# A change to a kernel

A Trainium2 kernel in raw Bass. Each change is traced through the code before it is run; then its result is given, and at the end why.

## The inputs

From the reference program:

~~~python
kernel_name = 'mk_macaron_d2_jaxref_r8_5faf2a'
~~~

The reference program's inputs, by name, type and shape:

~~~text
L0_attn_x: float32 [4, 512, 128]
L0_attn_W_DQ: float32 [128, 32]
L0_attn_W_UQ: float32 [32, 128]
L0_attn_W_QR: float32 [32, 64]
L0_attn_W_DKV: float32 [128, 32]
L0_attn_W_UK: float32 [32, 128]
L0_attn_W_UV: float32 [32, 128]
L0_attn_W_KR: float32 [128, 4]
L0_attn_W_O: float32 [128, 128]
L0_ffn_router_w: float32 [128, 8]
L0_ffn_expert_bias: float32 [8]
L0_ffn_w1: float32 [8, 128, 128]
L0_ffn_w2: float32 [8, 128, 128]
L0_ffn_w3: float32 [8, 128, 128]
L0_ffn_sw1: float32 [128, 128]
L0_ffn_sw2: float32 [128, 128]
L0_ffn_sw3: float32 [128, 128]
L1_attn_gate_W: float32 [1152, 128]
L1_attn_value_W: float32 [128, 128]
L1_attn_gamma: float32 [128]
L1_attn_beta: float32 [128]
L1_ffn_W_in: float32 [2040, 128]
L1_ffn_b_in: float32 [2040]
L1_ffn_W_out: float32 [128, 2040]
~~~

## The kernel

This version passes the check below. Parts that the changes do not touch are left out, as marked.

~~~python
from contextlib import ExitStack
import numpy as np
import concourse.bass as bass
from concourse import mybir
F32 = mybir.dt.float32
F32R = mybir.dt.float32r
BF16 = mybir.dt.bfloat16
ALU = mybir.AluOpType
ACT = mybir.ActivationFunctionType
AX = mybir.AxisListType
P = 128
NB = 4
L = 512
TT = L // P
NE = 8
NX = NE + 1
NH = 16
NPAIR = NH // 2
DL = 32
DH, DR = 8, 4
# ... lines 21 to 26 left out
QK_SCALE = float(1.0 / np.sqrt(np.float32(DH + DR)))
P_LOW = float(np.exp(-80.0 * QK_SCALE))
P_HIGH = float(np.exp(80.0 * QK_SCALE))
N_PHASES = 6
PHASES = ("moe0", "attn", "moe1", "tree0", "mix", "tree1")
# ... lines 32 to 35 left out
def shape_constants():
    ident = np.eye(P, dtype=np.float32)
    sel = np.zeros((P, NE, P), np.float32)
# ... lines 39 to 41 left out
    before = np.broadcast_to(np.tril(np.ones((NE, NE), np.float32), -1).reshape(1, -1), (P, NE * NE))
    path = np.zeros((P, P), np.float32)
    limit = np.zeros((P, 2), np.float32)
    row = {n: r for r, n in enumerate(inner_order())}
    for i in range(P):
        m, weight, rights = 127 + i, 1.0, 0.0
        while m > 0:
            parent = (m - 1) // 2
            right = m == 2 * parent + 2
            path[row[parent], i] = -weight if right else weight
            rights += weight if right else 0.0
            m = parent
            if row[m] == i:
                weight = 8.0
        limit[i] = 7.5 - rights, 0.5 - rights
    inv = np.float32(10000.0) ** (-np.arange(0, DR, 2, dtype=np.float32) / np.float32(DR))
    ang = np.arange(L, dtype=np.float32)[:, None] * inv.astype(np.float32)
    cos = np.repeat(np.cos(ang).astype(np.float32), 2, axis=1).T
# ... lines 60 to 71 stand in the diff
    out = {}
    out["x"] = g["L0_attn_x"]
    up = np.zeros((P, NX, 2, P), f)
    down = np.zeros((P, NX, P), f)
    up[:, 0, 0], up[:, 0, 1], down[:, 0] = g["L0_ffn_sw1"], g["L0_ffn_sw3"], g["L0_ffn_sw2"]
    up[:, 1:, 0] = g["L0_ffn_w1"].transpose(1, 0, 2)
    up[:, 1:, 1] = g["L0_ffn_w3"].transpose(1, 0, 2)
    down[:, 1:] = g["L0_ffn_w2"].transpose(1, 0, 2)
    out["up"], out["down"] = up.reshape(P, -1), down.reshape(P, -1)
    router = np.zeros((P, P), f)
    router[:, :NE] = g["L0_ffn_router_w"]
    out["router"] = router
    out["ebias"] = np.tile(g["L0_ffn_expert_bias"][None, :], (P, 1))
# ... lines 85 to 88 left out
    aw = np.zeros((P, 9, P), f)
    aw[:DL, 0], aw[:DL, 4] = g["L0_attn_W_DQ"].T, g["L0_attn_W_DKV"].T
    aw[:DL, 1], aw[:DL, 5], aw[:DL, 6] = uq, uk, g["L0_attn_W_UV"]
    for c, dims in enumerate(([0, 1, 2, 3], swap)):
        aw[:DL, 2 + c, :P // 2] = qr[:, :, dims].transpose(0, 2, 1).reshape(DL, P // 2)
        aw[:, 7 + c, P // 2:] = np.repeat(g["L0_attn_W_KR"][:, dims], NH, axis=1)
# ... lines 95 to 99 left out
    tin = np.zeros((P, TREES, 2, P), f)
    tout = np.zeros((P, TREES, 2, P), f)
    tb = np.zeros((P, TREES, 2), f)
# ... lines 103 to 108 left out
    mw = np.zeros((P, 10, P), f)
# ... lines 110 to 112 left out
    out["gb"] = np.tile(np.concatenate([g["L1_attn_gamma"], g["L1_attn_beta"]])[None, :], (P, 1))
    for name, a in shape_constants():
        out[name] = a
    return {k: np.ascontiguousarray(v) for k, v in out.items()}
def macaron(nc, d, out, n_phases=6):
    with ExitStack() as ctx:
        def sb(name, shape, dt=F32):
            return ctx.enter_context(nc.sbuf_tensor(name, shape, dt))
        def sem(name):
            return ctx.enter_context(nc.semaphore(name))
        X = sb("X", [P, NB * TT, P])
        xhi = sb("xhi", [P, NB * L], F32R)
        xlo = sb("xlo", [P, NB * L], F32R)
        xn = sb("xn", [P, TT, P])
        stats = sb("stats", [P, TT, 6])
        mv = sb("mv", [P, TT, 2])
        veps = sb("veps", [P, TT])
        rstd = sb("rstd", [P, TT])
        mhalf = sb("mhalf", [P, TT])
        yT = sb("yT", [P, L])
        UP_A, UP_B = slice(0, 4 * P), slice(4 * P, NX * 2 * P)
        ident = sb("ident_s", [P, P])
        before = sb("before_s", [P, NE, NE])
# ... lines 136 to 142 stand in the diff
        down = sb("down_s", [P, NX, P])
        wo = sb("wo_s", [P, P])
        up_hi = sb("up_hi", [P, NX * 2, P], F32R)
        up_lo = sb("up_lo", [P, NX * 2, P], F32R)
        raw_r = sb("raw_r", [P, P])
        router_hi = sb("router_hi", [P, P], F32R)
        router_lo = sb("router_lo", [P, P], F32R)
        sel = sb("sel_s", [P, NE, P], F32R)
        attw_hi = sb("attw_hi", [P, 5, P], F32R)
        attw_lo = sb("attw_lo", [P, 5, P], F32R)
        tin = sb("tin_s", [P, 2, NCH * P], F32R)
        tin_hi, tin_lo = (tin[:, i, :].rearrange("p (a b) -> p a b", a=NCH) for i in range(2))
        path = sb("path_s", [P, P], BF16)
# ... lines 156 to 161 left out
        pb = work[:].rearrange("p (a w) -> p a w", a=4)
        def rows(at, n):
            return work[:, at * L:(at + n) * L].rearrange("p (a l) -> p a l", a=n)
# ... lines 165 to 182 left out
        QS = sb("QS", [P, NPAIR, L], F32R)
        KS = sb("KS", [P, NPAIR, L], F32R)
        avT = sb("avT", [P, L])
        rden = sb("rden", [P, TT, 4])
        att = sb("att", [P, TT, NH, DH])
        attT = yT
# ... lines 189 to 194 left out
        bank = ctx.enter_context(nc.psum_tensor("bank", [P, 8, L], F32))
# ... lines 196 to 206 left out
        s_late = sem("late_consts_loaded")
        s_out = sem("out_stored")
        x_new = sem("x_new")
        ln_stat, ln_agg, ln_eps, ln_rstd, ln_xn = (sem("ln_" + k) for k in ("stat", "agg", "eps", "rstd", "xn"))
        xn_ps, x_hi_ready, x_lo_ready = sem("xn_transposed"), sem("x_hi_ready"), sem("x_lo_ready")
        y_sb, y_ps = sem("y_in_sbuf"), sem("y_token_major")
        w_hi = {k: sem(k + "_hi_ready") for k in ("up", "attw")}
        w_ready = {k: sem(k + "_split") for k in ("up", "router", "sel", "attw", "tin", "mixw", "path", "tout")}
        setup_v, setup_p = sem("vector_setup"), sem("pool_setup")
        S = {}
        for ph in PHASES:
            kind = ph[:-1] if ph[-1].isdigit() else ph
            names = {
# ... lines 220 to 226 stand in the diff
            }[kind]
            S[ph] = {n: sem(f"{ph}_{n}") for n in names}
        def phases():
            for p, name in enumerate(PHASES[:n_phases]):
                yield p, name
        def wait_apart(eng, s, value):
            eng.wait_ge(s, value)
            eng.nop(nofuse=True)
        def over_batches(p, body):
            more = p < n_phases - 1
            for b in range(NB):
                body(b, b == NB - 1, b == 0 or more)
        def summed(p, b):
# ... lines 240 to 252 left out
        def _(sp):
            def load_x(b):
                sp.dma_start(X[:, TT * b:TT * (b + 1), :], d["x"][b].rearrange("(c p) d -> p c d", p=P)).then_inc(s_x[b], 16)
            load_x(0)
            sp.dma_start(ident[:], d["ident"]).then_inc(s_const, 16)
            sp.dma_start(raw_r[:], d["router"]).then_inc(s_moe, 16)
            sp.dma_start(raw[:, UP_A], d["up"][:, UP_A]).then_inc(s_up[0], 16)
            load_x(1)
            sp.dma_start(before[:].rearrange("p a b -> p (a b)"), d["before"]).then_inc(s_moe, 16)
            sp.dma_start(ebias[:], d["ebias"]).then_inc(s_moe, 16)
            sp.dma_start(sel_raw, d["sel"]).then_inc(s_moe, 16)
            sp.dma_start(raw[:, UP_B], d["up"][:, UP_B]).then_inc(s_up[1], 16)
            sp.dma_start(down[:].rearrange("p a b -> p (a b)"), d["down"]).then_inc(s_down, 16)
            load_x(2)
# ... lines 267 to 273 stand in the diff
            sp.dma_start(attw_raw, d["attw"]).then_inc(s_raw["attw"], 16)
            def rows_out(b):
                for tiles, rows, done in (((q_hi, q_lo), q_rows, "q_lo"), ((k_hi, k_lo), k_rows, "k_lo")):
                    sp.wait_ge(S["attn"][done], b + 1)
                    for x in range(2):
                        sp.dma_start(rows[b % 2, x, 0:DH].rearrange("d h l -> (d h) l"), tiles[x].bitcast(F32)).then_inc(s_rows, 16)
                sp.wait_ge(S["attn"]["rot_lo"], b + 1)
                for x, tile in enumerate((r_hi, r_lo[:])):
                    for half, rows in enumerate((q_rows, k_rows)):
                        sp.dma_start(rows[b % 2, x, DH:DH + DR].rearrange("d h l -> (d h) l"),
                                     tile[64 * half:64 * half + 64, :].bitcast(F32)).then_inc(s_rows, 16)
            def slots_in(b, half):
                sp.wait_ge(s_rows, 128 * (b + 1))
                if b:
                    sp.wait_ge(S["attn"]["scores"], 2 * (NPAIR * (b - 1) + 4 * half + 4))
                s4, n = slice(4 * half, 4 * half + 4), DH + DR
                for j in range(2):
                    q, k = (rows[b % 2].rearrange("x d (j s) l -> j (x d) s l", j=2)[j][:, s4, :] for rows in (q_rows, k_rows))
                    r = 64 * j
                    for dst, src in ((QS[r:r + 2 * n, s4, :], q), (QS[r + 2 * n:r + 3 * n, s4, :], q[0:n]),
                                     (KS[r:r + n, s4, :], k[0:n]), (KS[r + n:r + 3 * n, s4, :], k)):
                        sp.dma_start(dst.bitcast(F32), src).then_inc(s_slots[half], 16)
# ... lines 296 to 312 left out
        def _(pool):
            def rstd_of(n):
                pool.wait_ge(ln_eps, n + 1)
                nc.gpsimd.tensor_tensor(rstd[:], veps[:], mhalf[:], ALU.pow).then_inc(ln_rstd, 1)
# ... lines 317 to 321 left out
            rstd_of(0)
            rstd_of(1)
# ... lines 324 to 327 left out
            rstd_of(2)
# ... lines 329 to 333 left out
            def rotated(b):
                s = S["attn"]
                pool.wait_ge(s["rope_cos"], b + 1)
                pool.wait_ge(s["rope_sin"], b + 1)
                nc.gpsimd.tensor_tensor(lgT[:], ck_x[:], lgT[:], ALU.add).then_inc(s["rot"], 1)
                pool.wait_ge(s["rot_hi"], b + 1)
                pool.wait_ge(s_rows, 128 * b)
                nc.gpsimd.tensor_tensor(r_lo[:], lgT[:], r_hi.bitcast(F32), ALU.subtract).then_inc(s["rot_lo"], 1)
            for p, ph in phases():
                s = S[ph]
                if ph == "moe0":
                    rstd_of(NB * (p + 1) - 1)
                    pool.wait_ge(s_late, 128)
                    nc.gpsimd.tensor_copy(path[:], path_raw).then_inc(w_ready["path"], 1)
                    if p < n_phases - 1:
                        for b in range(1, NB):
# ... lines 350 to 360 stand in the diff
                        if b == 0:
                            return
                        pool.wait_ge(S["mix"]["l_eps"], b)
                        nc.gpsimd.tensor_tensor(rstd[:], veps[:], mhalf[:], ALU.pow).then_inc(S["mix"]["l_rstd"], 1)
                    def body(b, last, renorm):
                        pool.wait_ge(s["v_wrap"], b + 1)
                        for i, g in enumerate((2, 5, 8)):
                            if i == 1:
                                mixture_rstd(b)
                            pool.wait_ge(s["gate"], 9 * b + g + 1)
                            pool.wait_ge(s["summed"], at_least(6 * b + 2 * i - 4))
                            sh = PADV + SHIFTS[g]
                            nc.gpsimd.tensor_tensor(prod_p[:, i, :], act_s[:, g % 3, :], vpad[:, sh:sh + L], ALU.mult).then_inc(s["prod_p"], 1)
                        if renorm:
                            rstd_of(NB * (p + 1) + b - 1)
                    over_batches(p, body)
                else:
                    if ph.startswith("tree"):
                        def body(b, last, renorm):
                            for t in range(TREES):
                                if t == 1 and after_mix(p, b):
                                    mixture_rstd(NB)
                                if t == (1 if b == 0 and not after_mix(p, b) else 3):
                                    if renorm:
                                        rstd_of(NB * (p + 1) + b - 1)
                                for i in (2 * t, 2 * t + 1):
                                    pool.wait_ge(s["h_hi"], NCH * b + i + 1)
                                    pool.wait_ge(s["outp"], at_least(NCH * b + i - 3))
                                    nc.gpsimd.tensor_tensor(node_lo[i % 4], h_s[:, i % 4, :], node_hi[i % 4].bitcast(F32),
                                                            ALU.subtract).then_inc(s["h_lo"], 1)
                        over_batches(p, body)
                        continue
                    rstd_of(NB * (p + 1) - 1)
                    if ph == "moe1":
# ... lines 395 to 398 left out
                        if p < n_phases - 1:
                            rstd_of(NB * (p + 1))
                        pool.wait_ge(s_raw["mixw"], 16)
                        split_weights("mixw", mix_hi[:], mix_lo[:], raw[:, 0:10 * P].rearrange("p (a b) -> p a b", a=10))
                        if p < n_phases - 1:
                            for b in range(2, NB):
                                rstd_of(NB * (p + 1) + b - 1)
        @block.scalar
        def _(act):
# ... lines 408 to 452 left out
            for p, ph in phases():
                s = S[ph]
                n0 = NB * (p + 1)
                if ph.startswith("moe"):
                    ahead = p + 1 == A and p < n_phases - 1
                    def body(b, last, renorm):
                        first = b == 0
                        tail_copy(p, b)
                        for i in range(NX):
                            act.wait_ge(s["gate_ps"], NX * b + i + 1)
                            act.wait_ge(s["h"], NX * b + max(i - 1, 0))
                            nc.scalar.activation(act_s[:, i % 2, :], bank[:, i % 2, :], ACT.Silu).then_inc(s["silu"], 1)
                            if first and i == 0:
                                if p == 0:
                                    weights_T(s, 0)
                                    up_high(1, UP_B)
                            if first and i in (1, 3) and p == 0:
                                x_high((i + 1) // 2, (i + 1) // 2)
                            if i == 5 and renorm:
                                x_high(n0 + b - 1, before_of(b))
                            if not last:
                                if i == 2:
                                    router_logits(s, b + 1)
                                if i == 4:
                                    router_exp(s, b + 1)
                                if i == 8:
                                    weights_T(s, b + 1)
                                if ahead and b == NB - 2 and i in (5, 7):
                                    attw_high((i - 5) // 2)
                            elif ahead:
                                if i == 1:
                                    queries_high(0, psR)
                                if i == 2:
                                    keys_high(0, psR)
                                if i == 5:
                                    rot_high(0)
# ... lines 489 to 493 left out
                    over_batches(p, body)
                elif ph == "attn":
                    def av_copy(i):
                        act.wait_ge(s["av"], i + 1)
                        act.wait_ge(s["avt_ps"], i)
                        copy(avT[:], bank[:, psR, :]).then_inc(s["avT"], 1)
                    def att_copy(b):
                        act.wait_ge(s["att_ps"], b + 1)
                        copy(attT[:], bank[:, psH, :]).then_inc(s["attT"], 1)
                    def exp(b, pr, part):
                        act.wait_ge(s["av"], at_least(4 * b + pr // 2 - 1))
                        act.wait_ge(s["scores"], 2 * (NPAIR * b + pr) + part + 1)
                        banks = slice(0, 2) if part == 0 else slice(2, 5)
                        nc.scalar.activation(pb[:, pr % 4, banks.start * L:banks.stop * L], bank[:, banks, :].rearrange("p a l -> p (a l)"),
                                             ACT.Exp, scale=QK_SCALE).then_inc(s["exp"], 1)
                    def body(b, last, renorm):
                        first = b == 0
                        for pr in range(NPAIR):
                            exp(b, pr, 0)
                            if pr == 3 and not first:
                                att_copy(b - 1)
                            exp(b, pr, 1)
                            if pr == 0 and not last:
                                queries_high(b + 1)
                            if pr == 1 and not last:
                                keys_high(b + 1)
                            if pr == 4 and not last:
                                rot_high(b + 1)
                            if last and p < n_phases - 1:
                                if pr == 2:
                                    router_logits(S["moe1"], 0, psH)
                                if pr == 3:
                                    router_exp(S["moe1"], 0)
                                if pr == 7:
                                    weights_T(S["moe1"], 0, psH)
                            if pr == 7 and renorm:
                                x_high(n0 + b - 1, before_of(b), psH)
                            if pr == 1:
                                act.wait_ge(s["v_ps"], b + 1)
                                act.wait_ge(s["av"], 4 * b)
                                copy(v_aug[:, :, :, 0:DH], bank[:, psH, :].rearrange("p (t h e) -> p t h e", t=TT, h=NH)).then_inc(s["v_sb"], 1)
                            if pr % 2 == 1 and not (first and pr == 1):
                                av_copy(4 * b + (pr - 1) // 2 - 1)
# ... lines 537 to 539 left out
                    over_batches(p, body)
                    av_copy(4 * NB - 1)
                    att_copy(NB - 1)
                elif ph.startswith("tree"):
                    def body(b, last, renorm):
                        first = b == 0
                        if first:
                            tail_copy(p, b)
                        for i in range(NCH):
                            act.wait_ge(s["logit_ps"], NCH * b + i + 1)
                            act.wait_ge(s["mask"], at_least(NCH * b + i - 3))
                            nc.scalar.activation(act_s[:, i % 4, :], bank[:, i % 4, :], ACT.Silu,
                                                 bias=tb[:, i:i + 1]).then_inc(s["silu"], 1)
                            if i > 1:
                                node_high(b, i - 2)
                            elif not first:
                                node_high(b - 1, NCH - 2 + i)
                            if i == 0 and after_mix(p, b):
                                x_high(n0 - 2, NB - 2)
                            if i == 3 and not first:
                                tail_copy(p, b)
                            if i == 11 and renorm:
                                x_high(n0 + b - 1, before_of(b))
                    def node_high(b, i):
                        act.wait_ge(s["mask"], NCH * b + i + 1)
# ... lines 565 to 568 left out
                    over_batches(p, body)
                    for i in (NCH - 2, NCH - 1):
                        node_high(NB - 1, i)
                elif ph == "mix":
                    def body(b, last, renorm):
                        first = b == 0
                        if first:
                            tail_copy(p, b)
                        act.wait_ge(s["v_ps"], b + 1)
                        act.wait_ge(s["prod_v"], 6 * b)
                        act.wait_ge(s["prod_p"], 3 * b)
                        copy(vpad[:, PADV:PADV + L], bank[:, psO, :]).then_inc(s["v_sb"], 1)
                        act.wait_ge(s["v_sb"], b + 1)
                        copy(vpad[:, 0:PADV], vpad[:, L:L + PADV])
                        copy(vpad[:, L + PADV:], vpad[:, PADV:2 * PADV]).then_inc(s["v_wrap"], 1)
                        for g in range(9):
                            act.wait_ge(s["gate_ps"], 9 * b + g + 1)
                            if g >= 3:
                                if g % 3 == 2:
                                    act.wait_ge(s["prod_p"], 3 * b + (g - 3) // 3 + 1)
                                else:
                                    act.wait_ge(s["prod_v"], 6 * b + 2 * ((g - 3) // 3) + (g - 3) % 3 + 1)
                            else:
                                act.wait_ge(s["prod_p"], 3 * b)
                                act.wait_ge(s["prod_v"], 6 * b)
                            nc.scalar.activation(act_s[:, g % 3, :], bank[:, g % 3, :], ACT.Sigmoid).then_inc(s["gate"], 1)
                            if g == 2 and not first:
                                tail_copy(p, b)
                            if g == 3 and not first:
                                x_high(n0 + b - 2, before_of(b + NB - 1))
                    over_batches(p, body)
                    act.wait_ge(s["prod_v"], 6 * NB)
                    act.wait_ge(s["prod_p"], 3 * NB)
            if PHASES[n_phases - 1] not in ("attn", "mix"):
                last = S[PHASES[n_phases - 1]]
                done, count = (last["down"], NX * NB) if "down" in last else (last["outp"], NCH * NB)
                y_copy(NB * (n_phases + 1) - 1, done, count)
        @block.vector
        def _(dve):
# ... lines 608 to 618 left out
            def normalised(n, b):
                dve.wait_ge(ln_rstd, n + 1)
                dve.wait_ge(xn_ps, n)
                for c in range(TT):
                    i = V.tensor_scalar(xn[:, c, :].rearrange("p (o d) -> p o d", o=1), X[:, bass.ds(b * TT + c, 1), :], mv[:, c, 0:1], rstd[:, c:c + 1],
                                        ALU.subtract, ALU.mult)
# ... lines 625 to 647 left out
            def mixture_norm(lb):
                m = S["mix"]
                dve.wait_ge(m["l_rstd"], lb + 1)
                for c in range(TT):
                    i = V.tensor_scalar(ln2[:, c, :], yT[:, c * P:(c + 1) * P], mv[:, c, 0:1], rstd[:, c:c + 1],
                                        ALU.subtract, ALU.mult)
                i.then_inc(y_ps, 1)
                dve.wait_ge(y_ps, NB * (PHASES.index("mix")) + lb + 1)
                V.tensor_tensor(ln2[:], ln2[:], gb[:, 0, :].unsqueeze(1).to_broadcast([P, TT, P]), ALU.mult).then_inc(m["l_g"], 1)
                dve.wait_ge(m["l_g"], 2 * lb + 1)
                V.tensor_tensor(ln2[:], ln2[:], gb[:, 1, :].unsqueeze(1).to_broadcast([P, TT, P]), ALU.add).then_inc(m["l_g"], 1)
# ... lines 659 to 682 left out
            def router_1(sM, b, bk):
# ... lines 684 to 689 left out
                V.tensor_tensor(rt[:, 1], rt[:, 0], rsum[:, 0, :].unsqueeze(2).to_broadcast([P, TT, NE]), ALU.subtract).then_inc(sM["r_exp_in"], 1)
            def router_2(sM, b, part):
                c = KR * b + 2
                k = [(0, 4, 6)[part]]
                def step(ins):
                    ins.then_inc(sM["r_chain"], 1)
                    k[0] += 1
                    dve.wait_ge(sM["r_chain"], c + k[0])
                mine = rt[:, 4].unsqueeze(3).to_broadcast([P, TT, NE, NE])
                theirs = rt[:, 4].unsqueeze(2).to_broadcast([P, TT, NE, NE])
                if part == 0:
# ... lines 701 to 703 left out
                    step(V.tensor_tensor(rt[:, 3], rt[:, 2], rsum[:, 2, :].unsqueeze(2).to_broadcast([P, TT, NE]), ALU.mult))
                    step(V.tensor_tensor(rt[:, 4], rt[:, 3], ebias[:].unsqueeze(1).to_broadcast([P, TT, NE]), ALU.add))
                    return
                if part == 1:
                    V.tensor_tensor(rcmp[:, 0], theirs, mine, ALU.is_gt)
                    step(V.tensor_tensor(rcmp[:, 1], theirs, mine, ALU.is_equal))
                    step(V.tensor_tensor(rcmp[:, 1], rcmp[:, 1], before[:].unsqueeze(1).to_broadcast([P, TT, NE, NE]), ALU.mult))
# ... lines 711 to 713 left out
                step(V.scalar_tensor_tensor(rt[:, 6], rt[:, 5], 2.0, rt[:, 3], ALU.is_lt, ALU.mult))
# ... lines 715 to 731 left out
            def roped(b, part, bk=psT):
                if b == 0 and part == 0:
                    dve.wait_ge(s_late, 128)
                dve.wait_ge(S["attn"]["prep_ps"], 4 * b + 3 + part)
                dve.wait_ge(S["attn"]["rot_lo"], b)
                name = ("rope_cos", "rope_sin")[part]
                V.tensor_tensor((ck_x, lgT)[part][:], bank[:, bk, :], (rope_cos, rope_sin)[part][:], ALU.mult).then_inc(S["attn"][name], 1)
            for p, ph in phases():
                s = S[ph]
                n0 = NB * (p + 1)
                if ph.startswith("moe"):
                    ahead = p + 1 == A and p < n_phases - 1
                    def body(b, last, renorm):
                        first = b == 0
                        for i in range(NX):
# ... lines 747 to 765 left out
                            if not last:
# ... lines 767 to 783 left out
                            if i:
                                dve.wait_ge(s["bc_ps"], NE * b + i)
                                V.tensor_tensor(a, a, bank[:, psG, :], ALU.mult).then_inc(s["sg"], 1)
                                dve.wait_ge(s["sg"], NE * b + i)
                            dve.wait_ge(s["up_ps"], j + 1)
                            V.tensor_tensor(h_s[:, i % 2, :], a, bank[:, 2 + i % 2, :], ALU.mult).then_inc(s["h"], 1)
                    if p == 0:
# ... lines 791 to 793 left out
                        dve.wait_ge(s_moe, 64)
                        V.tensor_copy(router_hi[:], raw_r[:]).then_inc(setup_v, 1)
                        dve.wait_ge(setup_v, 1)
                        V.tensor_tensor(router_lo[:], raw_r[:], router_hi[:].bitcast(F32), ALU.subtract).then_inc(w_ready["router"], 1)
                        x_low(0, 0)
                        up_low(0, UP_A)
                        V.tensor_copy(sel[:].rearrange("p a b -> p (a b)"), sel_raw).then_inc(w_ready["sel"], 1)
                        router_1(s, 0, psR)
                        dve.wait_ge(s_x[1], 16)
                        normalise(1, 1)
                        dve.wait_ge(setup_p, 4)
                        for part in range(3):
                            router_2(s, 0, part)
                    over_batches(p, body)
# ... lines 808 to 822 stand in the diff
                        V.reciprocal(rden[:], o[:, :, :, DH]).then_inc(s["rden"], 1)
                        dve.wait_ge(s["rden"], i + 1)
                        V.tensor_tensor(att[:, :, 4 * g:4 * g + 4, :], o[:, :, :, 0:DH],
                                        rden[:].unsqueeze(3).to_broadcast([P, TT, 4, DH]), ALU.mult).then_inc(s["att"], 1)
                    def body(b, last, renorm):
                        first = b == 0
                        for pr in range(NPAIR):
                            if pr in (4, 6) or pr in (0, 2) and not first:
                                heads(4 * b + (pr - 4) // 2, (pr // 2 + 2) % 4)
                            clip(b, pr, 0)
                            if not last:
                                if pr == 0:
                                    queries_low(b + 1)
                                if pr == 1:
                                    keys_low(b + 1)
                                if pr in (2, 3):
                                    roped(b + 1, pr - 2)
                            if pr == 5:
                                tail_add(p, b, renorm, psH)
                            if pr == 6 and renorm:
                                normalised(n0 + b - 1, before_of(b))
                            if last and p < n_phases - 1:
                                if pr == 3:
                                    router_1(S["moe1"], 0, psH)
                                if pr in (4, 5, 6):
                                    router_2(S["moe1"], 0, pr - 4)
                            if pr == 7 and renorm:
                                x_low(n0 + b - 1, before_of(b), psH)
                            clip(b, pr, 1)
                    over_batches(p, body)
# ... lines 853 to 857 left out
                elif ph.startswith("tree"):
                    def body(b, last, renorm):
# ... lines 860 to 863 left out
                        for t in range(TREES):
# ... lines 865 to 880 left out
                            for c in range(2):
# ... lines 882 to 885 left out
                                V.scalar_tensor_tensor(h_s[:, (i + c) % 4, :], bank[:, 6 + t % 2, :], limit[:, c:c + 1],
                                                       act_s[:, (i + c) % 4, :], ALU.is_lt, ALU.mult).then_inc(s["mask"], 1)
                    over_batches(p, body)
                elif ph == "mix":
                    def body(b, last, renorm):
                        first = b == 0
                        dve.wait_ge(s["v_wrap"], b + 1)
                        for i, g in enumerate((0, 1, 3, 4, 6, 7)):
                            j = 6 * b + i
                            dve.wait_ge(s["gate"], 9 * b + g + 1)
                            sh = PADV + SHIFTS[g]
                            k = i // 2
                            if i % 2 == 0:
                                dve.wait_ge(s["summed"], at_least(6 * b + 2 * k - 5))
                            dst = prod_v[:, k, :] if i % 2 == 0 else prod_v2[:, k % 2, :]
                            V.tensor_tensor(dst, act_s[:, g % 3, :], vpad[:, sh:sh + L], ALU.mult).then_inc(s["prod_v"], 1)
                            if i % 2:
                                dve.wait_ge(s["prod_v"], 6 * b + i + 1)
                                V.tensor_tensor(prod_v[:, k, :], prod_v[:, k, :], dst, ALU.add).then_inc(s["pair_v"], 1)
                            if i == 2:
                                tail_stats(p, b)
                            if i == 4:
                                tail_norm(p, b)
                                tail_add(p, b, False)
                            if i == 0 and not first:
                                normalised(n0 + b - 2, before_of(b + NB - 1))
                            if i == 3 and not first:
                                x_low(n0 + b - 2, before_of(b + NB - 1))
                        normalise(n0 + b - 1, before_of(b))
                    over_batches(p, body)
# ... lines 916 to 918 left out
        def _(pe):
# ... lines 920 to 966 left out
            def attw_products(k, bk=psR):
# ... lines 968 to 971 left out
                at = 4 * k * P
                ins = mm(bank[:, bk, 0:(3 - k) * P], attw_raw[:, at:at + P], attw_raw[:, at + P:at + (4 - k) * P], start=True, stop=(k == 1))
                if k == 0:
                    ins = mm(bank[:, bk, P:3 * P], ident[:], attw_raw[:, 7 * P:9 * P], start=False, stop=True)
                ins.then_inc(S["attn"]["w_ps"], 1)
# ... lines 977 to 986 left out
            for p, ph in phases():
                s = S[ph]
                n0 = NB * (p + 1)
                if ph.startswith("moe"):
# ... lines 991 to 996 left out
                    def body(b, last, renorm):
                        first = b == 0
                        for i in range(NX):
# ... lines 1000 to 1020 left out
                            if not last:
# ... lines 1022 to 1042 left out
                    over_batches(p, body)
                    ysb += NB
                elif ph == "attn":
                    def scores(b, pr, part):
                        i = NPAIR * b + pr
                        if pr % 4 == 0:
                            pe.wait_ge(s_slots[pr // 4], 128 * (b + 1))
                        pe.wait_ge(s["exp"], at_least(2 * i - 1 + part))
                        order = (((0, 0, 0, 0), (1, 0, 1, 0)),
                                 ((1, 2, 4, L // 2), (0, 3, 2, 0), (1, 3, 3, 0), (0, 1, 2, P), (1, 1, 3, P), (0, 2, 4, 0)))[part]
                        for j, kt, bk, col in order:
                            r = slice(64 * j, 64 * j + 3 * (DH + DR))
                            if (j, kt) == (0, 2):
                                pe.wait_ge(s["half"], i + 1)
                            ins = mm(bank[:, bk, col:col + L - P * kt], KS[r, pr, kt * P:(kt + 1) * P], QS[r, pr, kt * P:L], start=True, stop=True)
                            if (j, kt) == (1, 2):
                                ins.then_inc(s["half"], 1)
                        ins.then_inc(s["scores"], 1)
# ... lines 1061 to 1067 stand in the diff
                        for q in range(4):
                            c = at + stride * (q % 2)
                            ins = mm(bank[32 * q:32 * q + 32, psR, kt * P:L], v_aug[:, kt, 4 * g + q, :],
                                     pb[:, (2 * g + q // 2) % 4, c:c + L - P * kt], start=(kt == 0), stop=(kt == 2))
                        if kt == 2:
                            ins.then_inc(s["av"], 1)
                    def heads_T(i):
                        pe.wait_ge(s["avT"], i + 1)
                        shared(s["att"], i + 1)
                        for c in range(TT):
                            ins = xpose(bank[:, psH, c * P:(c + 1) * P], avT[:, c * P:(c + 1) * P])
                        ins.then_inc(s["avt_ps"], 1)
                    def att_T(b):
                        pe.wait_ge(s["att"], 4 * b + 4)
                        shared(s["attT"], b + 1)
                        for c in range(TT):
                            ins = xpose(bank[:, psH, c * P:(c + 1) * P], att[:, c].rearrange("p h e -> p (h e)"))
                        ins.then_inc(s["att_ps"], 1)
                    def output(b):
                        pe.wait_ge(s["attT"], b + 1)
                        shared(x_new, NB * p + b + 1, psH)
                        for c in range(TT):
                            ins = mm(bank[:, psH, c * P:(c + 1) * P], attT[:, c * P:(c + 1) * P], wo[:], start=True, stop=True)
                        ins.then_inc(y_ps, 1)
                    def batch_values(b):
                        shared(s["v_sb"], b + 1)
                        hi, lo = (attw[:, 4, :] for attw in (attw_hi, attw_lo))
                        for c in range(TT):
                            at = slice(b * L + c * P, b * L + (c + 1) * P)
                            dst = bank[:, psH, c * P:(c + 1) * P]
                            mm(dst, xhi[:, at], hi, start=(c == 0), stop=False)
                            mm(dst, xhi[:, at], lo, start=False, stop=False)
                            ins = mm(dst, xlo[:, at], hi, start=False, stop=(c == TT - 1))
                        ins.then_inc(s["v_ps"], 1)
                    def body(b, last, renorm):
                        first = b == 0
                        for pr in range(NPAIR):
                            nb, npr = (b, pr + 1) if pr < NPAIR - 1 else (b + 1, 0)
                            nxt = not (last and pr == NPAIR - 1)
                            if nxt:
                                scores(nb, npr, 0)
# ... lines 1109 to 1114 left out
                            if nxt:
                                scores(nb, npr, 1)
                            if pr < 4 and not last:
# ... lines 1118 to 1124 left out
                            if last and p < n_phases - 1:
# ... lines 1126 to 1143 left out
                    scores(0, 0, 0)
                    pe.wait_ge(y_sb, ysb)
                    pe.wait_ge(x_lo_ready, n0 - 1)
                    scores(0, 0, 1)
                    over_batches(p, body)
                    heads_T(4 * NB - 2)
                    for part in range(4):
                        values(NB, part // 2, part % 2)
                    if p < n_phases - 1:
                        pe.wait_ge(s["exp"], 2 * NPAIR * NB)
# ... lines 1154 to 1160 left out
                elif ph.startswith("tree"):
# ... lines 1162 to 1166 left out
                    def count(b, t):
# ... lines 1168 to 1170 left out
                        pe.wait_ge(s["mask"], at_least(NCH * b + 2 * t - 2))
# ... lines 1172 to 1180 left out
                    def body(b, last, renorm):
                        first = b == 0
                        if first:
                            pe.wait_ge(x_lo_ready, NB * p + 1)
                            logits(0, 0)
                            logits(0, 1)
                        for t in range(TREES):
                            nb, nt = (b, t + 1) if t < TREES - 1 else (b + 1, 0)
                            nxt = not (last and t == TREES - 1)
                            if nxt and nt == 0:
                                pe.wait_ge(x_lo_ready, NB * p + b + 2)
                            if nxt:
                                logits(nb, 2 * nt)
                            count(b, t)
                            if nxt:
                                logits(nb, 2 * nt + 1)
                            if t == 0 and after_mix(p, b):
                                xn_T(n0 - 2)
                            if t == (0 if first else 2):
                                tail_T(p, b, renorm)
                            if t == 5 and renorm:
                                xn_T(n0 + b - 1)
                            if t or not first:
                                for i in (2 * t - 2, 2 * t - 1):
                                    out_mm(b if t else b - 1, i % NCH)
# ... lines 1206 to 1209 left out
                    over_batches(p, body)
# ... lines 1211 to 1213 left out
                elif ph == "mix":
                    def add_product(b, j):
# ... lines 1216 to 1223 left out
                        for c in range(TT):
                            ins = mm(bank[:, psG, c * P:(c + 1) * P], src[:, c * P:(c + 1) * P], ident[:],
                                     start=(j == 0 and c == 0), stop=(j == 5 and c == TT - 1))
                        ins.then_inc(s["summed"], 1)
                    def body(b, last, renorm):
                        pe.wait_ge(x_lo_ready, NB * p + b + 1)
                        if b == 0:
                            pe.wait_ge(y_sb, ysb)
                        else:
                            pe.wait_ge(s["v_sb"], b)
                        three(bank[:, psO, :], mix_hi[:, 0, :], mix_lo[:, 0, :], b).then_inc(s["v_ps"], 1)
                        for g in range(9):
                            pe.wait_ge(s["gate"], 9 * b + max(g - 2, 0))
                            three(bank[:, g % 3, :], mix_hi[:, g + 1, :], mix_lo[:, g + 1, :], b).then_inc(s["gate_ps"], 1)
                            if g in (3, 4, 6, 8):
                                add_product(b, (3, 4, 6, 8).index(g))
                            elif g < 2 and not (b == 0):
                                add_product(b - 1, g + 4)
                            if g == 2:
                                tail_T(p, b, renorm)
                            if g == 3 and not (b == 0):
                                xn_T(n0 + b - 2)
                    pe.wait_ge(w_ready["mixw"], 1)
                    over_batches(p, body)
# ... lines 1248 to 1253 left out
def kernel(**inputs):
# ... lines 1255 to 1259 left out
    d = {name: nc.dram_tensor("in_" + name, a.shape, _mybir.dt.float32, kind="ExternalInput").ap() for name, a in arrays.items()}
    out = nc.dram_tensor("out", arrays["x"].shape, _mybir.dt.float32, kind="ExternalOutput").ap()
# ... lines 1262 to 1264 left out
~~~

## The check

Each version is built for the chip and then run in the instruction-level simulator with its race detector on. The run must end, and the outputs must be finite and agree with the reference within bounds. A version can fail by a data race, a semaphore race, a deadlock, NaN or inf, wrong values, a read of memory that it has not written, or a refusal by the build. The simulator fills memory that was never written with NaN and refuses most reads of bytes that still belong to an earlier tile.

## Change 1, to the kernel above

~~~diff
--- before.py
+++ after.py
@@ -60,12 +60,10 @@
     sin = np.repeat(np.sin(ang).astype(np.float32), 2, axis=1).T * np.array([-1, 1, -1, 1], np.float32)[:, None]
     rope_cos, rope_sin = (np.tile(np.repeat(a, NH, axis=0), (2, 1)) for a in (cos, sin))
     k, q = np.arange(P)[:, None], np.arange(P)[None, :]
-    cap = np.where(k <= q, np.float32(P_HIGH), np.float32(0)).astype(np.float32)
-    high = np.full((P, P), P_HIGH, np.float32)
-    caps = np.concatenate([cap, cap, cap, cap, cap, high, cap, high], axis=1)
+    tri = (k <= q).astype(np.float32)
     return [("ident", ident), ("sel", sel.reshape(P, -1)), ("before", np.ascontiguousarray(before)),
             ("path", path), ("limit", limit), ("rope_cos", rope_cos), ("rope_sin", rope_sin),
-            ("caps", caps)]
+            ("tri", np.concatenate([tri, tri], axis=1))]
 def lay_out(x):
     g = {k: np.asarray(v) for k, v in x.items()}
     f = np.float32
@@ -136,7 +134,7 @@
         limit = sb("limit_s", [P, 2])
         rope_cos = sb("rope_cos_s", [P, L])
         rope_sin = sb("rope_sin_s", [P, L])
-        caps = sb("caps_s", [P, 2, L])
+        tri = sb("tri_s", [P, 2, P])
         ebias = sb("ebias_s", [P, NE])
         gb = sb("gb_s", [P, 2, P])
         tb = sb("tb_s", [P, NCH])
@@ -220,7 +218,7 @@
                 "moe": ("gate_ps", "up_ps", "bc_ps", "silu", "sg", "h", "down", "lg_ps", "lg_sb", "lgt_ps",
                         "r_exp_in", "r_exp", "r_chain", "ghl", "ghl_ps", "gT"),
                 "attn": ("w_ps", "prep_ps", "q_hi", "q_lo", "k_hi", "k_lo", "rope_cos", "rope_sin", "rot", "rot_hi", "rot_lo",
-                         "v_ps", "v_sb", "half", "scores", "exp", "clip", "av", "avT", "avt_ps", "rden", "att", "att_ps", "attT"),
+                         "v_ps", "v_sb", "half", "scores", "exp", "clip", "mask", "av", "avT", "avt_ps", "rden", "att", "att_ps", "attT"),
                 "tree": ("logit_ps", "silu", "dec", "cnt", "mask", "h_hi", "h_lo", "outp"),
                 "mix": ("v_ps", "v_sb", "v_wrap", "gate_ps", "gate", "prod_v", "pair_v", "prod_p", "summed",
                         "l_stat", "l_agg", "l_eps", "l_rstd", "l_g"),
@@ -267,7 +265,7 @@
             load_x(3)
             for t, name in ((rope_cos, "rope_cos"), (rope_sin, "rope_sin"), (limit, "limit"), (tb, "tb"), (wo, "wo")):
                 sp.dma_start(t[:], d[name]).then_inc(s_late, 16)
-            for t, name in ((caps, "caps"), (gb, "gb")):
+            for t, name in ((tri, "tri"), (gb, "gb")):
                 sp.dma_start(t[:].rearrange("p a b -> p (a b)"), d[name]).then_inc(s_late, 16)
             sp.dma_start(path_raw, d["path"]).then_inc(s_late, 16)
             sp.wait_ge(w_ready["up"], 2)
@@ -350,11 +348,25 @@
                             rstd_of(NB * (p + 1) + b - 1)
                         rotated(0)
                 elif ph == "attn":
-                    def body(b, last, renorm):
-                        if not last:
-                            rotated(b + 1)
-                        if renorm:
-                            rstd_of(NB * (p + 1) + b - 1)
+                    def mask(b, pr, part):
+                        pool.wait_ge(s["clip"], 2 * (NPAIR * b + pr) + part + 1)
+                        if part == 0:
+                            t = pb[:, pr % 4, 0:2 * L].rearrange("p (j l) -> p j l", j=2)[:, :, 0:P]
+                            ins = nc.gpsimd.tensor_tensor(t, t, tri[:], ALU.mult)
+                        else:
+                            t = pb[:, pr % 4, 2 * L:4 * L].rearrange("p (j k l) -> p j k l", j=2, k=4)[:, :, 0:2, :]
+                            nc.gpsimd.tensor_tensor(t, t, tri[:].unsqueeze(2).to_broadcast([P, 2, 2, P]), ALU.mult)
+                            t = pb[:, pr % 4, 4 * L:5 * L].rearrange("p (j k l) -> p j k l", j=2, k=2)[:, :, 0, :]
+                            ins = nc.gpsimd.tensor_tensor(t, t, tri[:], ALU.mult)
+                        ins.then_inc(s["mask"], 1)
+                    def body(b, last, renorm):
+                        for pr in range(NPAIR):
+                            if pr == 4 and not last:
+                                rotated(b + 1)
+                            if pr == 7 and renorm:
+                                rstd_of(NB * (p + 1) + b - 1)
+                            mask(b, pr, 0)
+                            mask(b, pr, 1)
                     over_batches(p, body)
                 elif ph == "mix":
                     def mixture_rstd(b):
@@ -808,15 +820,9 @@
                 elif ph == "attn":
                     def clip(b, pr, part):
                         dve.wait_ge(s["exp"], 2 * (NPAIR * b + pr) + part + 1)
-                        w = P * (1 + part)
-                        t = pb[:, pr % 4, 2 * L * part:2 * L * (part + 1)].rearrange("p (j l) -> p j l", j=2)
-                        cap = caps[:, 0, 0:2 * w].rearrange("p (j l) -> p j l", j=2)
-                        V.scalar_tensor_tensor(t[:, :, 0:w], t[:, :, 0:w], P_LOW, cap, ALU.max, ALU.min)
-                        ins = V.tensor_scalar(t[:, :, w:L], t[:, :, w:L], P_LOW, P_HIGH, ALU.max, ALU.min)
-                        if part:
-                            t = pb[:, pr % 4, 4 * L:5 * L]
-                            ins = V.scalar_tensor_tensor(t, t, P_LOW, caps[:, 1, :], ALU.max, ALU.min)
-                        ins.then_inc(s["clip"], 1)
+                        at, w = ((0, 2 * L), (2 * L, 3 * L))[part]
+                        t = pb[:, pr % 4, at:at + w]
+                        V.tensor_scalar(t, t, P_LOW, P_HIGH, ALU.max, ALU.min).then_inc(s["clip"], 1)
                     def heads(i, g):
                         dve.wait_ge(s["avt_ps"], i + 1)
                         o = bank[:, psH, :].rearrange("p (t h e) -> p t h e", t=TT, h=4)
@@ -1061,7 +1067,7 @@
                     def values(b, pr, part):
                         b, g = (b - 1, 3) if pr < 2 else (b, (pr - 2) // 2)
                         kt, at, stride = ((0, 0, L), (1, 2 * L + P, L), (3, 2 * L, L), (2, 4 * L, L // 2))[2 * (pr % 2) + part]
-                        pe.wait_ge(s["clip"], 2 * (NPAIR * b + 2 * g + 1) + (1 if kt == 0 else 2))
+                        pe.wait_ge(s["mask"], 2 * (NPAIR * b + 2 * g + 1) + (1 if kt == 0 else 2))
                         if kt == 0:
                             pe.wait_ge(s["v_sb"], b + 1)
                             pe.wait_ge(s["avT"], at_least(4 * b + g))
~~~

### Trace

1. The diff in order:
   - Host constants: `caps` [128, 1024] becomes `tri` [128, 256].
   - SBUF: `caps_s` [P, 2, L] becomes `tri_s` [P, 2, P].
   - Semaphores: `attn` gains `mask`.
   - SP: the late load moves `tri` instead of `caps`, still +16 on `s_late`.
   - Pool, `attn`: new `mask(b, pr, part)` multiplies blocks of `pb` by `tri` in place. `rotated(b + 1)` moves to pr 4 and `rstd_of(NB*(p+1)+b-1)` to pr 7.
   - Vector: `clip` becomes one `tensor_scalar` per part, columns 0:2L and 2L:5L of the slot.
   - PE: `values` waits on `mask` instead of `clip`.

2. Constant and load. `np.concatenate([tri, tri], axis=1)` is 128 x 256, matching `tri[:]` flattened. The late loads number 5 + 2 + 1 = 8, so `s_late` still reaches 128. Pool runs `pool.wait_ge(s_late, 128)` in moe0 before any `mask`, so `tri` is written before its first read. The SBUF need shrinks from 4096 to 1024 bytes per partition.

3. Does the mask hit the diagonal blocks? Part 0: kt 0 for j 0 and 1 sits at column 0 of banks 0 and 1, and the view takes 0:P of each half of 0:2L. Part 1: banks 2 and 3 hold kt 3 at 0:128 and kt 1 from 128, whose diagonal is 128:256; the view takes blocks 0 and 1 of each bank. Bank 4 holds kt 2 for j 0 at 0:256 and for j 1 at 256:512; the view takes 0:128 and 256:384. All eight blocks match. The old cap gave min(value, 0) = 0 where masked and P_HIGH elsewhere, and the product with 0 or 1 on clipped finite values gives the same.

4. Operand legality. `pb` is a view of `work`, and ACT writes it from PSUM, so it is in SBUF. The Trainium skill's PSUM page bars GpSimd from PSUM only, and no mask operand is there. The `work` declaration is left out, so its dtype cannot be checked. The broadcast of `tri` by `unsqueeze(2)` to [P, 2, 2, P] agrees with the view's shape.

5. Is slot reuse ordered? `exp(b, 4, 0)` overwrites slot 0 after `av` >= 4b + 1. That count follows group 0's last matmul, and `values` for it waited for `mask` >= 2*(8b+1)+2 = 16b + 4, covering both parts of pairs 0 and 1. In part 1 only the second multiply increments. Each Q7 core works through its share in order per the GPSIMD page of the Trainium skill, so the last instruction's all-core completion covers the first. The two multiplies touch different columns. Closed.

6. Can `rotated(b + 1)` at pr 4 block? Its `rope_cos` and `rope_sin` come from Vector at pr 2 and pr 3, the latter ahead of `clip(b, 3, 1)`, which Pool has already needed. It then waits for `rot_hi`, from ACT's `rot_high(b + 1)` after `exp(b, 4, 1)`. That exp needs `av` >= 4b + 1, hence masks of pairs 0 and 1, already issued by Pool, plus scores of pair 4, which wait on exps of pair 3. None needs a mask of pair 4. No cycle on the printed lines.

7. Can `rstd_of` at pr 7 block? Take p = 1, b = 0, n0 = 8. `renorm` is `b == 0 or more`, so true. Vector's loop at pr 6 runs, in order: `heads`, `clip(0, 6, 0)`, then `if pr == 6 and renorm: normalised(n0 + b - 1, ...)`, possibly `router_2`, and last `clip(b, pr, 1)`. `normalised(7, ...)` opens with `dve.wait_ge(ln_rstd, n + 1)`, so it needs `ln_rstd` >= 8.

8. Who supplies the eighth increment? `ln_rstd` rises in `rstd_of`. Pool's printed calls before attn are 0, 1, 2, then in moe0 `rstd_of(NB*(p+1)-1)` = 3 and, over b = 1..3, 4, 5, 6. That makes seven. The eighth is `rstd_of(NB*(p+1)+b-1)` = `rstd_of(7)` in attn's body. `mixture_rstd` raises `l_rstd`, another semaphore.

9. Pool's new order for b = 0 is mask(0,0) through mask(6,0), mask(6,1), then at pr 7 `rstd_of(7)`. `mask(0, 6, 1)` waits for `clip` >= 2*6 + 1 + 1 = 14. `clip` is incremented once per `clip` call, and the fourteenth is `clip(0, 6, 1)`.

10. Join the two. Vector stands in `normalised(7)` with 13 clips issued, waiting for `ln_rstd` 8. Pool stands before mask(0,6,1) waiting for `clip` 14, and `rstd_of(7)` is behind it in its stream. Vector's fourteenth clip is behind `normalised(7)`. Both streams are in order, so neither moves. Does something else raise either count? The printed increments for `clip` are only in `clip()` and for `ln_rstd` only in `rstd_of`. Before the change Pool's body held no clip wait, and `rstd_of` could run as soon as `ln_eps` arrived after `tail_add` at pr 5. The cycle is new.

11. The remaining place is `values` at PE: for g = 3 it needs mask 2*7+1 = 15 or 16, which would stay unmet after step 10. This is a consequence rather than a separate fault.

12. Weighing: masking geometry, constants and slot reuse hold. The Vector/Pool cycle at the first batch's pr 6 depends on no timing. The forecast is that the kernel stops there, with Vector on `ln_rstd` >= 8 and Pool on `clip` >= 14, before any output is compared.

Verdict before the run: it deadlocks (chance of passing: 3 in 100).

### Result

The version deadlocked.

~~~text
DeadlockException: Deadlock detected!
simulate(): machine quiescent with 18 timeline(s) still parked — deadlock:
  core 0 I-1137: parked on SemWait { wait: SyncWait { sync_type: semaphore, id: 124, ant_name: Some("xn_transposed"), wait_mode: sem_ge_imm, wait_value: Some(8), wait_reg: None }, receive_overhead_ns: 8 }
  core 0 I-135: parked on SemWait { wait: SyncWait { sync_type: semaphore, id: 160, ant_name: Some("attn_q_lo"), wait_mode: sem_ge_imm, wait_value: Some(3), wait_reg: None }, receive_overhead_ns: 0 }
  core 0 I-278: parked on SemWait { wait: SyncWait { sync_type: semaphore, id: 173, ant_name: Some("attn_clip"), wait_mode: sem_ge_imm, wait_value: Some(14), wait_reg: None }, receive_overhead_ns: 35 }
[cut]
~~~

## Trying a fix

Step 10 found it: `attn_clip` 14 is Pool's wait in `mask(0, 6, 1)`, ahead of `rstd_of(7)`; `xn_transposed` 8 fits ACT's `x_high(7)` downstream. The message is cut before `ln_rstd` 8. Repair: issue `rstd_of` before pair 6's masks.

~~~diff
--- before.py
+++ after.py
@@ -364,5 +364,5 @@
                             if pr == 4 and not last:
                                 rotated(b + 1)
-                            if pr == 7 and renorm:
+                            if pr == 6 and renorm:
                                 rstd_of(NB * (p + 1) + b - 1)
                             mask(b, pr, 0)
~~~

Pool now issues `rstd_of` after `mask(b, 5, 1)`, which needs only clips ahead of `normalised`. Its own wait on `ln_eps` likely ends with `tail_add` at pr 5, so Vector can reach `clip(b, 6, 1)`. The number and order of increments stay the same, and no space is added. The remaining risk is a wait in the left-out lines, or a fault in later batches that the stop hid; step 5 on slot reuse speaks against the latter. Chance of passing: 88 in 100.

The patched version passed the check.

The run confirms that `rstd_of` ahead of pair 6's masks ends the deadlock, and that the new masks give values within bounds; it was not run on a chip. The patch cures the cycle and keeps the whole change. It gives up one freedom: Pool's wait on `ln_eps` now precedes `mask(b, 6, 0)`. That `tail_add` ends this wait was a guess at left-out lines. The order of increments stays the same only within each semaphore: the patch moves the increment of `ln_rstd` ahead of the two of `mask` for pair 6.

## Why change 1 failed

The rule comes from the code: each engine's stream meets its waits in program order, so an increment placed behind a wait that depends on it never comes. Before the change Pool's `attn` body had no wait on `clip`, which protected `rstd_of`. A chip would hang as well (not run): the Trainium skill's page on debugging hangs names an unsatisfiable set of semaphore waits as a cause.

The trace in hindsight. The forecast was right, by the real cause; steps 7 to 10 decided it. Step 6 leaves out the wait `pool.wait_ge(s_rows, 128 * b)` inside `rotated`, which is 128 for `rotated(1)`; the patched version keeps `rotated(b + 1)` at pr 4, so that placement does not deadlock in the simulator. Step 10's remark that `ln_eps` arrives after `tail_add` rests on left-out lines, and its "as soon as" is too strong: before the change `rotated(1)` also stood ahead of `rstd_of(7)` in Pool's stream. Step 4 concludes that `pb` is in SBUF because ACT writes it from PSUM; that reason does not hold, since ACT can write PSUM too, but `bank` takes all eight PSUM banks, so the conclusion stands. Step 4 left the dtype of `work` open; the build and the passing run accept the operands. The pass also supports steps 3 and 5 on mask geometry and slot reuse, in the simulator only. Step 11 named a consequence, which goes away with the cycle.

To carry over. When an engine that already supplies a semaphore gets new waits on another engine's progress, take each old increment it still owes, and check that no new wait placed ahead of it depends, directly or through a further engine, on an instruction that stands behind a wait for that increment.
